# A change to a kernel

A Trainium2 kernel in raw Bass. Each change is traced through the code before it is run; then its result is given, and at the end why.

## The inputs

From the reference program:

~~~python
kernel_name = 'mk_flamingo_gated_d1_seqx_r2_091c78'
~~~

The reference program's inputs, by name, type and shape:

~~~text
x: float32 [16, 256, 512]
ctx_1024: float32 [16, 256, 512]
g_xattn: float32 [1]
g_ffn: float32 [1]
L0_xattn_Wq: float32 [512, 512]
L0_xattn_Wk: float32 [512, 512]
L0_xattn_Wv: float32 [512, 512]
L0_xattn_Wo: float32 [512, 512]
L0_xattn_bo: float32 [512]
L0_ffn_router_w: float32 [512, 8]
L0_ffn_w_gate: float32 [8, 512, 256]
L0_ffn_w_up: float32 [8, 512, 256]
L0_ffn_w_down: float32 [8, 256, 512]
L0_ffn_ws_gate: float32 [512, 512]
L0_ffn_ws_up: float32 [512, 512]
L0_ffn_ws_down: float32 [512, 512]
~~~

## The kernel

This version passes the check below. Parts that the changes do not touch are left out, as marked.

~~~python
from contextlib import ExitStack
from typing import Callable, NamedTuple
import concourse.bass as bass
from concourse import mybir
F32 = mybir.dt.float32
F32R = mybir.dt.float32r
F16 = mybir.dt.float16
BF16 = mybir.dt.bfloat16
I32 = mybir.dt.int32
ALU = mybir.AluOpType
ACT = mybir.ActivationFunctionType
AX = mybir.AxisListType
P = 128
B, S, D = 16, 256, 512
H = 16
DH = D // H
C = D // P
JH = P // DH
T = S // P
# ... lines 20 to 25 left out
BT = BLK // P
FC = F // P
RSQRT_MAGIC = float(0x5F3759DF)
DMA = 16
HATS = 4
class At:
    def __init__(self, r, step, k):
        self.r, self.step, self.k = r, step, k
    def __add__(self, k):
        return At(self.r, self.step, self.k + k)
    def parity(self):
        return self.k % 2
    def over(self, n):
        return At(self.r, self.step // n, self.k // n)
    def times(self, c, plus=0):
        fixed = c * self.k + plus
        return fixed if isinstance(self.r, int) else self.r * (c * self.step) + fixed
def wait(eng, sem, value):
    if not isinstance(value, int) or value > 0:
        eng.wait_ge(sem, value)
def row(view, index):
    v = index.times(1)
    if isinstance(v, int):
        return view[v]
    names = ["o", "p", "t", "d"][: len(view.shape)]
    rest = " ".join(names[2:])
    return view[bass.ds(v, 1)].rearrange(f"o p {rest} -> (o p) {rest}")
# ... lines 53 to 73 left out
class Attended(NamedTuple):
# ... lines 75 to 83 left out
    xt_done: object
# ... lines 85 to 88 left out
class Slots(NamedTuple):
# ... lines 90 to 97 left out
    moments: int
# ... lines 99 to 105 left out
def gated_block(nc, x, ctx_t, g_xattn, g_ffn, wq_t, wk_t, wv_t, wo_t, bo, router, w_gate, w_up, w_down, out):
    with ExitStack() as ctx:
        def sb(name, shape, dt=F32):
            return ctx.enter_context(nc.sbuf_tensor(name, shape, dt))
        ident = sb("ident", [P, P])
        gates, tanh_gates = sb("gates", [P, 2]), sb("tanh_gates", [P, 2])
        x1 = nc.dram_tensor("x1_between", [B * S, D], F32, kind="Internal").ap()
        x1t = nc.dram_tensor("x1_hat_t", [HATS, P, C, S], F32, kind="Internal").ap()
        done = Attended(*(ctx.enter_context(nc.semaphore(n)) for n in Attended._fields))
        with ExitStack() as memory:
            attention_block = attention(nc, ctx, memory, x, ctx_t, g_xattn, g_ffn, wq_t, wk_t, wv_t, wo_t, bo, x1, x1t, done,
                                        ident, gates, tanh_gates)
        start, second = experts(nc, ctx, x1, x1t, done, router, w_gate, w_up, w_down, out, ident, tanh_gates)
        first = attention_block(start)
        with nc.Block() as block:
            @block.sync
            def _(sp):
                first.sync(sp)
                second.sync(sp)
            @block.gpsimd
            def _(pool):
                first.gpsimd(pool)
                second.gpsimd(pool)
            @block.scalar
            def _(act):
                first.scalar(act)
                second.scalar(act)
            @block.vector
            def _(dve):
                first.vector(dve)
                second.vector(dve)
            @block.tensor
            def _(pe):
                first.tensor(pe)
                second.tensor(pe)
def attention(nc, ctx, memory, x, ctx_t, g_xattn, g_ffn, wq_t, wk_t, wv_t, wo_t, bo, x1, x1t, done, ident, gates, tanh_gates):
    def sb(name, shape, dt=F32):
        return memory.enter_context(nc.sbuf_tensor(name, shape, dt))
    def psum(name, shape):
        return memory.enter_context(nc.psum_tensor(name, shape, F32))
    def sem(name):
        return ctx.enter_context(nc.semaphore(name))
    WQ, WK, WV, WO = range(4)
    RAW_ORDER = (WK, WV, WQ, WO)
    HD = D // 2
    N_RAW = len(RAW_ORDER) * 2
    x_hat, x_hat_t = sb("x_hat", [P, T, D]), sb("x_hat_t", [P, C, S])
    x_in = sb("x_in", [P, T, D])
    c_in = sb("c_in", [P, C, S])
    w_parts = [[sb(f"w_{n}{mat}", [P, C, D], F32R) for n in ("hi", "lo")] for mat in (WQ, WK, WV)]
    c_hi, c_lo = sb("c_hi", [P, C, S], F32R), sb("c_lo", [P, C, S], F32R)
# ... lines 157 to 163 stand in the diff
    w_parts.append([sb(f"w_{n}{WO}", [P, C, D], F32R) for n in ("hi", "lo")])
    v_parts.append(sb("v_parts1", [P, T, 3, D], BF16))
    t_hi, t_lo = sb("t_hi", [P, C, S], F32R), sb("t_lo", [P, C, S], F32R)
    with ExitStack() as weights_first:
        raw = [weights_first.enter_context(nc.sbuf_tensor(f"raw{n}", [P, C, HD], F32))[:] for n in range(N_RAW)]
    RING, TURNED, HALVES = 6, 8, 6
    odd = heads_of(1)
    q_parts, k_parts = zip(even, odd)
    probs = [sb(f"probs{i}", [P, 3 * P]) for i in range(RING // 2)]
    halves = [sb(f"halves{i}", [P, 2, 3 * P], F16) for i in range(HALVES // 2)]
    turned = [sb(f"turned{i}", [P, 2, 3, P], F16) for i in range(TURNED // 2)]
    sb("raw_space", [P, P * 2])
    def w_of(part, mat):
        return w_parts[mat][part][:]
    probs += [sb(f"probs{i}", [P, 3 * P]) for i in range(RING // 2, RING)]
    halves += [sb(f"halves{i}", [P, 2, 3 * P], F16) for i in range(HALVES // 2, HALVES)]
    turned += [sb(f"turned{i}", [P, 2, 3, P], F16) for i in range(TURNED // 2, TURNED)]
    Y_LATE = 2
    y = sb("y", [P, Y_LATE + 1, T, D // 2])
    y_sum = sb("y_sum", [P, T * JH, DH])
    mask = sb("mask", [P, 2 * P])
    bias = sb("bias", [P, D])
    x_res = sb("x_res", [P, T, D])
    neg_max = sb("neg_max", [P, H, T])
    row_sum = sb("row_sum", [P, H, T])
    row_inv = sb("row_inv", [P, JH, T])
    stats, mv = sb("stats", [P, T, 6]), sb("mv", [P, T, 2])
    var_eps, shifted = sb("var_eps", [P, T]), sb("shifted", [P, T], I32)
    half_var, rstd, newton = sb("half_var", [P, T]), sb("rstd", [P, T]), sb("newton", [P, T])
    stats2, mv2 = sb("stats2", [P, 6]), sb("mv2", [P, 2])
    var_eps2, shifted2 = sb("var_eps2", [P, 1]), sb("shifted2", [P, 1], I32)
    half_var2, rstd2, newton2 = sb("half_var2", [P, 1]), sb("rstd2", [P, 1]), sb("newton2", [P, 1])
    offset2 = sb("offset2", [P, 1])
    bank = [psum(f"bank{i}", [P, D]) for i in range(2)]
    scores = psum("scores", [P, JH, P + 3 * P])
    sc_ps = [scores[:, j, :] for j in range(JH)]
    y_ps = psum("y_values", [P, T, JH, 2, DH])
    rows_ps = psum("rows_t", [P, D])
    rstd_ps = scores[:, JH - 1, 0:T]
    y_sum_ps = scores[:, 0:T, 0:P].rearrange("p t (h d) -> p t h d", d=DH)
    x1_stored, x1t_stored, x1_made, x_hat_made, hat_t_made, scores_done, o_done, v_done = done[:8]
    q_done, xt_done, c_lo_made, max_made, pv_done, v3_made = done[8:]
    row_chain, guess2_made, pool_chain2 = sem("row_chain"), sem("guess2_made"), sem("pool_chain2")
    rstd2_made, offset2_made, hat_loaded = sem("rstd2_made"), sem("offset2_made"), sem("hat_loaded")
    raw_loaded = [sem(f"raw_loaded{i}") for i in range(2 * C)]
    small_loaded = sem("small_loaded")
    x_loaded, c_loaded, res_loaded = sem("x_loaded"), sem("c_loaded"), sem("res_loaded")
    ident_made, mask_made, bias_made = sem("ident_made"), sem("mask_made"), sem("bias_made")
    pool_chain, rstd_made = sem("pool_chain"), sem("rstd_made")
    res_made = sem("res_made")
    pool_passed, dve_passed, sp_passed = sem("pool_passed"), sem("dve_passed"), sem("sp_passed")
    w_hi_made, tanh_made, c_hi_made = sem("w_hi_made"), sem("tanh_made"), sem("c_hi_made")
    xt_hi_made, q_hi_made, k_hi_made = sem("xt_hi_made"), sem("q_hi_made"), sem("k_hi_made")
    v1_made, v2_made, yt_hi_made = sem("v1_made"), sem("v2_made"), sem("yt_hi_made")
    probs_made, p_hi_made = sem("probs_made"), sem("p_hi_made")
    w_lo_made, guess_made, norm_chain = sem("w_lo_made"), sem("guess_made"), sem("norm_chain")
    xn_made, group_chain = sem("xn_made"), sem("group_chain")
    xt_lo_made, q_lo_made, k_lo_made = sem("xt_lo_made"), sem("q_lo_made"), sem("k_lo_made")
    v_rest_made, p_lo_made = sem("v_rest_made"), sem("p_lo_made")
    yt_lo_made = sem("yt_lo_made")
    y_made, rstd_kept = sem("y_made"), sem("rstd_kept")
    k_done, yt_done, hat_t_done = sem("k_done"), sem("yt_done"), sem("hat_t_done")
    p_turned = [sem(f"p_turned{i}") for i in range(HALVES)]
    p_lo_late = sem("p_lo_late")
    x_v = x.rearrange("(b t p) d -> b p t d", p=P, t=T)
    x1_v = x1.rearrange("(b t p) d -> b p t d", p=P, t=T)
    c_v = ctx_t.rearrange("(c p) (b t) -> b p c t", p=P, b=B)
    w_v = [w.rearrange("(c p) o -> p c o", p=P) for w in (wq_t, wk_t, wv_t, wo_t)]
    PAIR = 2
    def iterations(eng, run):
        for i in range(-1, B + 1):
            run(At(0, 2, i))
    def has(i, ahead):
        return not isinstance(i.r, int) or 0 <= i.k + ahead < B
    def lagging(i, s, lag):
        back = s < lag
        if not has(i, -back):
            return None
        return i + (-1 if back else 0), (s - lag) % H
    LATE_HEADS = H * (B - 2) + 8
    SPLIT_LAG, TURN_LAG, PV_LAG = 1, 2, 9
# ... lines 245 to 252 stand in the diff
    def places(i):
        return First if i.k == -1 else Usual
    Y_SLOTS, Y_EVAC = (8, 10), (9, 11)
    O_SLOTS, O_EVAC = ((12, 13), (14, 15)), (14, 15)
    FIRST_XN_SLOT, BIAS_SLOT = 3, 10
    RES_SLOT, MOMENTS_SLOT, STD_SLOT, HAT_SLOT = 6, 0, 2, 6
    HAT_FIRST, HAT_T_SLOT, HAT_T_EVAC = 4, 13, 14
    def hat_tile(i):
        k = i.k - HAT_FIRST
        return k if 0 <= k < HATS * T else None
    def on_pool(k):
        return k < LATE_HEADS or k % 2 == 1
    def nth(k):
        return sum(on_pool(m) == on_pool(k) for m in range(k))
    def scores_of(k, t):
        return sc_ps[k % JH][:, P:2 * P] if t == 0 else sc_ps[k % JH][:, 2 * P:]
    def probs_of(k, t):
        return probs[k % RING][:, 0:P] if t == 0 else probs[k % RING][:, P:]
    def is_last(i):
        return isinstance(i.r, int) and i.k == B - 1
    def is_tail(b, g):
        return b.k == B - 1 and g >= H // JH - 2
    def is_end(i):
        return isinstance(i.r, int) and i.k == B
    def head(b, h):
        return b.k * H + h
    def phase(i):
        return i.k - (B - 2)
    W_HI_AT, W_LO_AT = {2: 4, 3: 5, 10: 6, 11: 7}, {5: 4, 6: 5, 11: 6, 13: 7}
    def build(start):
        def sync(sp):
            sp.dma_start(c_in[:], c_v[0]).then_inc(c_loaded, DMA)
            for n in range(N_RAW):
# ... lines 286 to 292 stand in the diff
            sp.wait_ge(c_lo_made, 1)
            sp.dma_start(c_in[:], c_v[1]).then_inc(c_loaded, DMA)
            def rows_again(k):
                b, t = k // T, k % T
                sp.wait_ge(x1_stored, DMA * (b + 1))
                wait(sp, hat_t_made, k - 1)
                sp.dma_start(x_hat[:, t, :], x1_v[b][:, t, :]).then_inc(hat_loaded, DMA)
            def store_hat(b):
                sp.wait_ge(hat_t_made, T * (b + 1))
                sp.dma_start(x1t[b], x_hat_t[:]).then_inc(x1t_stored, DMA)
            def turn(k):
                wait(sp, pv_done, k - TURNED + 1)
                sp.sem_inc(sp_passed, 1)
                sp.wait_ge(p_lo_made if on_pool(k) else p_lo_late, nth(k) + 1)
                sp.dma_start(turned[k % TURNED][:].rearrange("p x t q -> p (x t) q"), halves[k % HALVES][:].rearrange("p x k -> p (x k)"),
                             transpose=True).then_inc(p_turned[k % HALVES], DMA)
            def run(i):
                n, o, ln = i + 1, i + -1, i + 2
                k = hat_tile(i + -1)
                for s in range(H):
                    if (bh := lagging(i, s, TURN_LAG)):
                        turn(head(*bh))
                    if s == (2 if is_end(i) else 0) and has(i, -2):
                        sp.wait_ge(x1_made, (i + -2).times(T, T))
                        sp.dma_start(row(x1_v, i + -2), x_res[:]).then_inc(x1_stored, DMA)
                    if s == 2 and k is not None and k % T == T - 1:
                        store_hat(k // T)
                    if s in X_T_LOADS and phase(i) == 0:
                        start.sync(sp, phase(i), X_T_LOADS.index(s))
                    if s == 1 and phase(i) == 2:
                        start.sync(sp, phase(i), 0)
                    if s == RES_LOAD and has(i, -1):
                        wait(sp, x1_stored, o.times(DMA))
                        sp.dma_start(x_res[:], row(x_v, o)).then_inc(res_loaded, DMA)
# ... lines 327 to 335 stand in the diff
                    if s == C_LOAD and has(i, 2) and has(i, 0):
                        sp.wait_ge(c_lo_made, ln.times(1))
                        sp.dma_start(c_in[:], row(c_v, ln)).then_inc(c_loaded, DMA)
            iterations(sp, run)
            sp.wait_ge(x1_made, T * B)
            sp.dma_start(x1_v[B - 1], x_res[:]).then_inc(x1_stored, DMA)
        def gpsimd(pool):
            pool.memset(ident[:], 0.0).then_inc(pool_chain, 1)
            pool.memset(mask[:], 0.0).then_inc(pool_chain, 1)
            pool.wait_ge(pool_chain, 2)
            pool.affine_select(out=ident[:], in_=ident[:], compare_op=ALU.not_equal, fill=1.0, base=0,
                               pattern=[[-1, P]], channel_multiplier=1).then_inc(ident_made, 1)
            pool.affine_select(out=mask[:, P:], in_=mask[:, P:], compare_op=ALU.is_ge, fill=NEG, base=0,
                               pattern=[[-1, P]], channel_multiplier=1).then_inc(mask_made, 1)
            NEWTON, ROW_NEWTON = 11, 12
            def inverse_std(ln):
                pool.wait_ge(guess_made, ln.times(1, 1))
                first = 2 + NEWTON * ln.k
                base = 0 if isinstance(ln.r, int) else ln.r * (NEWTON * ln.step)
                newton_rsqrt(pool, pool_chain, pool_passed, [first, base], rstd[:], half_var[:], newton[:], rstd_made)
            def row_inverse_std(k):
                pool.wait_ge(guess2_made, k + 1)
                newton_rsqrt(pool, pool_chain2, pool_passed, [ROW_NEWTON * k, 0], rstd2[:], half_var2[:], newton2[:], rstd2_made)
                pool.wait_ge(rstd2_made, k + 1)
                pool.tensor_tensor(offset2[:], mv2[:, 0:1], rstd2[:], ALU.mult).then_inc(pool_chain2, 1)
                pool.wait_ge(pool_chain2, ROW_NEWTON * (k + 1))
                pool.tensor_scalar(offset2[:], offset2[:], -1.0, None, ALU.mult).then_inc(offset2_made, 1)
            def context_lo(n):
                pool.wait_ge(c_hi_made, n.times(1, 1))
                pool.tensor_tensor(c_lo[:], c_in[:], c_hi[:].bitcast(F32), ALU.subtract).then_inc(c_lo_made, 1)
            def run(i):
                n, o, ln = i + 1, i + -1, i + 2
                for s in range(H):
                    if (bh := lagging(i, s, SPLIT_LAG)) and on_pool(head(*bh)):
                        k = head(*bh)
                        pool.wait_ge(p_hi_made, k + 1)
                        pool.tensor_tensor(halves[k % HALVES][:, 1, :], probs[k % RING][:], halves[k % HALVES][:, 0, :],
                                           ALU.subtract).then_inc(p_lo_made, 1)
                    if s in places(i).v_split and has(i, 1):
                        t, parts = places(i).v_split.index(s), v_parts[n.parity()]
                        pool.wait_ge(v2_made, n.times(T, t + 1))
                        pool.tensor_tensor(parts[:, t, 2, :], v_rest[t][:], parts[:, t, 1, :], ALU.subtract).then_inc(v3_made, 1)
                    if s == places(i).context and has(i, 2):
                        context_lo(ln)
                    if s == BIAS_SLOT and has(i, 0) and not has(i, -1):
                        pool.wait_ge(small_loaded, 3 * DMA)
                        pool.wait_ge(tanh_made, 1)
                        pool.tensor_scalar(bias[:], bias[:], tanh_gates[:, 0:1], None, ALU.mult).then_inc(bias_made, 1)
                        pool.wait_ge(bias_made, 1)
                    if s == RES_SLOT and has(i, -1):
# ... lines 386 to 392 stand in the diff
                    if phase(i) >= 0:
                        start.gpsimd(pool, phase(i), s)
            context_lo(At(0, 2, 0))
            inverse_std(At(0, 2, 0))
            iterations(pool, run)
        def scalar(act):
            def context_hi(n):
                act.wait_ge(c_loaded, n.times(DMA, DMA))
                wait(act, v_done, n.times(T))
                act.copy(c_hi[:], c_in[:]).then_inc(c_hi_made, 1)
            context_hi(At(0, 2, 0))
            def weights_hi(n):
                act.wait_ge(raw_loaded[n], DMA)
                act.copy(w_of(0, RAW_ORDER[n // 2])[:, :, (n % 2) * HD:(n % 2 + 1) * HD], raw[n]).then_inc(w_hi_made, 1)
            for n in range(4):
                weights_hi(n)
            act.wait_ge(small_loaded, 3 * DMA)
            act.activation(tanh_gates[:], gates[:], ACT.Tanh).then_inc(tanh_made, 1)
            def rows_hi(t, src, made):
                act.copy(t_hi[:, :, t * P:(t + 1) * P], src[:].rearrange("p (c t) -> p c t", c=C)).then_inc(made, 1)
            def normalise_rows(k):
                act.wait_ge(offset2_made, k + 1)
                act.activation(x_hat[:, k % T, :], x_hat[:, k % T, :], ACT.Identity, bias=offset2[:],
                               scale=rstd2[:]).then_inc(x_hat_made, 1)
            def keep_hat(k):
                act.wait_ge(hat_t_done, k + 1)
                wait(act, x1t_stored, DMA * (k // T))
                act.copy(x_hat_t[:, :, k % T * P:(k % T + 1) * P],
                         rows_ps[:].rearrange("p (c t) -> p c t", c=C)).then_inc(hat_t_made, 1)
            def run(i):
                n, o, ln = i + 1, i + -1, i + 2
                for s in range(H):
                    if has(i, 1):
                        if s in places(i).v_evac:
                            t, parts = places(i).v_evac.index(s), v_parts[n.parity()]
                            act.wait_ge(v_done, n.times(T, t + 1))
                            if t == 0:
                                wait(act, pv_done, n.times(H, -H))
                            act.copy(parts[:, t, 0, :], bank[t][:]).then_inc(v1_made, 1)
                        if s in places(i).v_split:
                            t, parts = places(i).v_split.index(s), v_parts[n.parity()]
                            act.wait_ge(v_rest_made, n.times(T, t + 1))
                            act.copy(parts[:, t, 1, :], v_rest[t][:]).then_inc(v2_made, 1)
                        if s in places(i).x_evac:
                            t = places(i).x_evac.index(s)
                            act.wait_ge(xt_done, n.times(T, t + 1))
                            if t == 0:
                                wait(act, q_done, n.times(2))
                                wait(act, o_done, n.times(T, -2 * T))
                            rows_hi(t, rows_ps, xt_hi_made)
                        for slots, hi, done, made in ((places(i).q_evac, q_parts[n.parity()][0], q_done, q_hi_made),
                                                      (K_EVAC, k_parts[n.parity()][0], k_done, k_hi_made)):
                            if s in slots:
                                u = slots.index(s)
                                act.wait_ge(done, n.times(2, u + 1))
                                if u == 0 and n.k == 1:
                                    act.wait_ge(w_lo_made, N_RAW)
                                elif u == 0:
                                    wait(act, scores_done, n.times(H, -H))
                                act.copy(hi[:, PAIR * u:PAIR * (u + 1), :],
                                         bank[u][:].rearrange("p (m t) -> p m t", m=PAIR)).then_inc(made, 1)
                    if s in Y_EVAC and has(i, -1):
                        t = Y_EVAC.index(s)
                        act.wait_ge(yt_done, o.times(T, t + 1))
                        if t == 0 and has(i, 1):
                            act.wait_ge(q_done, n.times(2, 2))
                        elif t == 0:
                            wait(act, o_done, o.times(T))
                        rows_hi(t, rows_ps, yt_hi_made)
                    if (bh := lagging(i, s, SPLIT_LAG)):
                        k = head(*bh)
                        if k >= HALVES:
                            act.wait_ge(p_turned[k % HALVES], DMA * (k // HALVES))
                        act.wait_ge(probs_made, k + 1)
                        act.copy(halves[k % HALVES][:, 0, :], probs[k % RING][:]).then_inc(p_hi_made, 1)
                    if has(i, 0):
                        act.wait_ge(max_made, i.times(H, s + 1))
                        for t in range(T):
                            p = probs_of(head(i, s), t)
                            ins = act.activation(p, p, ACT.Exp, bias=neg_max[:, s, t:t + 1], scale=-1.0,
                                                 accum_out=row_sum[:, s, t:t + 1])
                        ins.then_inc(probs_made, 1)
                    if s == places(i).context and has(i, 2):
                        context_hi(ln)
                    if s in W_HI_AT and not has(i, 0) and has(i, 1):
                        weights_hi(W_HI_AT[s])
                    if s == HAT_SLOT and hat_tile(i) is not None:
                        normalise_rows(hat_tile(i))
                    if s == HAT_T_EVAC and hat_tile(i) is not None:
                        keep_hat(hat_tile(i))
                    if phase(i) >= 0:
                        start.scalar(act, phase(i), s)
            iterations(act, run)
        def vector(dve):
            NORM_STEPS = 2 * T + 2
            PER_GROUP = 2
# ... lines 489 to 495 stand in the diff
                for t in range(T):
                    dve.bn_aggr(mv[:, t, :], stats[:, t, :]).then_inc(norm_chain, 1)
                dve.wait_ge(norm_chain, ln.times(NORM_STEPS, 2 * T))
                dve.tensor_scalar(var_eps[:], mv[:, :, 1], EPS, None, ALU.add).then_inc(norm_chain, 1)
                dve.wait_ge(norm_chain, ln.times(NORM_STEPS, 2 * T + 1))
                dve.tensor_scalar(shifted[:], var_eps[:].bitcast(I32), 1, None,
                                  ALU.logical_shift_right).then_inc(norm_chain, 1)
                dve.tensor_scalar(half_var[:], var_eps[:], -0.5, None, ALU.mult)
                dve.wait_ge(norm_chain, ln.times(NORM_STEPS, 2 * T + 2))
                dve.tensor_scalar(rstd[:].bitcast(I32), shifted[:], -1.0, RSQRT_MAGIC, ALU.mult,
                                  ALU.add).then_inc(guess_made, 1)
            def normalise(ln):
                dve.wait_ge(rstd_made, ln.times(1, 1))
                wait(dve, xn_made, ln.times(T))
# ... lines 510 to 516 stand in the diff
                dve.wait_ge(w_hi_made, n + 1)
                hi, lo = (w_of(k, RAW_ORDER[n // 2])[:, :, (n % 2) * HD:(n % 2 + 1) * HD] for k in range(2))
                dve.tensor_tensor(lo, raw[n], hi.bitcast(F32), ALU.subtract).then_inc(w_lo_made, 1)
            weights_lo(0)
            weights_lo(1)
            statistics(At(0, 2, 0))
            weights_lo(2)
            weights_lo(3)
            dve.wait_ge(mask_made, 1)
            def rows_lo(t, src, made):
                part = slice(t * P, (t + 1) * P)
                dve.tensor_tensor(t_lo[:, :, part], src[:].rearrange("p (c t) -> p c t", c=C),
                                  t_hi[:, :, part].bitcast(F32), ALU.subtract).then_inc(made, 1)
            def close_group(b, g):
                steps = PER_GROUP * (H // JH)
                first, heads = PER_GROUP * g, slice(JH * g, JH * (g + 1))
                dve.wait_ge(pv_done, b.times(H, JH * (g + 1)))
                if b.k == B - 1 and g == H // JH - 1:
                    dve.wait_ge(y_made, H // JH * b.k + g)
                if g in (0, 2):
                    wait(dve, yt_done, b.times(T, -T if g == 0 else 0))
                dve.reciprocal(row_inv[:], row_sum[:, heads, :]).then_inc(group_chain, 1)
                whole = y_sum[:].rearrange("p (t h) d -> p t h d", t=T) if is_tail(b, g) else y_sum_ps
                dve.tensor_reduce(whole, y_ps[:].rearrange("p t h x d -> p t h d x"), AX.X,
                                  ALU.add).then_inc(group_chain, 1)
                dve.wait_ge(group_chain, b.times(steps, first + PER_GROUP))
                part, at = (b.parity(), g * P) if g < 2 else (Y_LATE, (g - 2) * P)
                dve.tensor_tensor(y[:, part, :, at:at + P].rearrange("p t (h d) -> p t h d", d=DH),
                                  whole,
                                  row_inv[:].rearrange("p h t -> p t h").unsqueeze(3).to_broadcast([P, T, JH, DH]),
                                  ALU.mult).then_inc(y_made, 1)
            def residual(o, t):
                dve.wait_ge(o_done, o.times(T, t + 1))
                dve.wait_ge(res_made, o.times(T, t + 1))
                dve.scalar_tensor_tensor(out=x_res[:, t, :], in0=bank[t][:], scalar=tanh_gates[:, 0:1],
                                         in1=x_res[:, t, :], op0=ALU.mult, op1=ALU.add).then_inc(x1_made, 1)
            ROW_STEPS = 4
            def row_moments(k):
                dve.wait_ge(hat_loaded, DMA * (k + 1))
                dve.bn_stats(stats2[:], x_hat[:, k % T, :]).then_inc(row_chain, 1)
                dve.wait_ge(row_chain, ROW_STEPS * k + 1)
                wait(dve, x_hat_made, k)
# ... lines 559 to 568 left out
            def run(i):
                n, o, ln = i + 1, i + -1, i + 2
                for s in range(H):
                    for ahead in MAXIMA[s % JH] if has(i, 0) else ():
# ... lines 573 to 582 left out
                    if has(i, 1):
                        if s in places(i).v_evac:
                            t = places(i).v_evac.index(s)
                            dve.wait_ge(v1_made, n.times(T, t + 1))
                            wait(dve, v3_made, n.times(T, t + 1 - T))
                            dve.tensor_tensor(v_rest[t][:], bank[t][:], v_parts[n.parity()][:, t, 0, :],
                                              ALU.subtract).then_inc(v_rest_made, 1)
                        if s in places(i).x_evac:
                            t = places(i).x_evac.index(s)
                            dve.wait_ge(xt_hi_made, n.times(T, t + 1))
                            rows_lo(t, rows_ps, xt_lo_made)
                        for slots, (hi, lo), hi_made, made in ((places(i).q_evac, q_parts[n.parity()], q_hi_made, q_lo_made),
# ... lines 595 to 601 left out
                    if has(i, -1):
                        if s in Y_EVAC:
                            t = Y_EVAC.index(s)
                            dve.wait_ge(yt_hi_made, o.times(T, t + 1))
                            rows_lo(t, rows_ps, yt_lo_made)
# ... lines 607 to 613 left out
                    if (bh := lagging(i, s, GROUP_LAG)) and bh[1] % JH == 0:
                        close_group(bh[0], bh[1] // JH)
                    if s in W_LO_AT and not has(i, 0) and has(i, 1):
# ... lines 617 to 621 left out
                    if s == places(i).moments and has(i, 2):
                        statistics(ln)
                    if s == FIRST_XN_SLOT and not has(i, 0) and has(i, 1):
                        normalise(n)
                    if s == places(i).normal and has(i, 2):
                        normalise(ln)
                    if s == O_EVAC[1] and has(i, -1):
                        residual(o, 1)
            iterations(dve, run)
        def tensor(pe):
            pe.wait_ge(ident_made, 1)
            PASSES = ((0, 0), (1, 0), (0, 1))
            HALF_CHUNKS = (range(0, C // 2), range(C // 2, C))
            def transpose_rows(chunk, dst):
                for c in range(C):
                    ins = pe.transpose(dst[:, c * P:(c + 1) * P], chunk(c), ident[:])
                return ins
            def y_chunk(b, t, c):
                return y[:, b.parity() if c < 2 else Y_LATE, t, c % 2 * P:(c % 2 + 1) * P]
            def three_pass(dst, stationary, moving, chunks=range(C)):
                for c in chunks:
                    for k, (a, b) in enumerate(PASSES):
                        ins = pe.matmul(dst, stationary[a](c), moving[b](c), start=(c == 0 and k == 0),
                                        stop=(c == C - 1 and k == len(PASSES) - 1))
                return ins
            def weight(mat, lo=0, hi=D):
                return lambda c: w_of(0, mat)[:, c, lo:hi], lambda c: w_of(1, mat)[:, c, lo:hi]
            def rows(hi, lo, part=slice(0, S)):
                return lambda c: hi[:, c, part], lambda c: lo[:, c, part]
            def tile(t):
                return slice(t * P, (t + 1) * P)
            def split(mat, first, halves=2):
                wait(pe, w_lo_made, 2 * RAW_ORDER.index(mat) + halves if first else 0)
            def project(m, mat, src, done):
                ins = three_pass(bank[m // PAIR][:, (m % PAIR) * S:(m % PAIR + 1) * S],
                                 weight(mat, m * P, (m + 1) * P), src)
                if m % PAIR == PAIR - 1:
                    ins.then_inc(done, 1)
            def units(i, s):
                n, o = i + 1, i + -1
                first = isinstance(n.r, int) and n.k == 0
                if has(i, 1):
                    if s in K_SLOTS:
                        m = K_SLOTS.index(s)
                        if m == 0:
                            pe.wait_ge(c_lo_made, n.times(1, 1))
                            split(WK, first, 1)
                        elif m == PAIR:
                            split(WK, first)
                        if m % PAIR == 0 and n.k == 1:
                            pe.wait_ge(q_lo_made, m // PAIR + 1)
                        elif m % PAIR == 0 and n.k == 2:
                            pe.wait_ge(v_rest_made, T * (n.k - 1) + m // PAIR + 1)
                        elif m % PAIR == 0:
                            wait(pe, x1_made, T * (n.k - 3) + m // PAIR + 1)
                        project(m, WK, rows(c_hi, c_lo), k_done)
                    if s in places(i).x:
                        t = places(i).x.index(s)
                        pe.wait_ge(xn_made, n.times(T, t + 1))
                        if t == 0 and hat_tile(i + -1) is not None:
# ... lines 682 to 688 stand in the diff
                            split(WQ, first, 1)
                            pe.wait_ge(xt_lo_made, n.times(T, T))
                        elif m == PAIR:
                            split(WQ, first)
                        if m % PAIR == 0 and first:
                            pe.wait_ge(v_rest_made, m // PAIR + 1)
                        elif m % PAIR == 0:
                            pe.wait_ge(k_lo_made, n.times(2, m // PAIR + 1))
                        project(m, WQ, rows(t_hi, t_lo), q_done)
                    for t in range(T):
                        if s in places(i).v[t]:
                            half = places(i).v[t].index(s)
                            if half == 0 and t == 0:
                                split(WV, first)
                            if half == 0 and first:
                                pe.wait_ge(k_lo_made, t + 1)
                            elif half == 0:
                                pe.wait_ge(q_lo_made, n.times(2, t + 1))
                            ins = three_pass(bank[t][:], rows(c_hi, c_lo, tile(t)), weight(WV), HALF_CHUNKS[half])
                            if half == 1:
                                ins.then_inc(v_done, 1)
                if has(i, -1):
                    if s in Y_SLOTS:
                        t = Y_SLOTS.index(s)
                        if t == 0:
                            pe.wait_ge(y_made, o.times(H // JH, H // JH))
                        if t == 1:
                            pe.wait_ge(yt_lo_made, o.times(T, 1))
                        transpose_rows(lambda c: y_chunk(o, t, c), rows_ps).then_inc(yt_done, 1)
                    for t in range(T):
                        if s in O_SLOTS[t]:
                            half = O_SLOTS[t].index(s)
                            if half == 0 and t == 0:
                                split(WO, isinstance(o.r, int) and o.k == 0)
                                pe.wait_ge(yt_lo_made, o.times(T, T))
                            if half == 0 and has(i, 1):
                                pe.wait_ge(v_rest_made, n.times(T, t + 1))
                            elif half == 0:
                                wait(pe, x1_made, o.times(T, t + 1 - T))
                            ins = three_pass(bank[t][:], rows(t_hi, t_lo, tile(t)), weight(WO), HALF_CHUNKS[half])
                            if half == 1:
                                ins.then_inc(o_done, 1)
            def group_scores(i, g):
# ... lines 732 to 734 left out
                wait(pe, max_made, head(i, JH * g))
                if g == 0 and has(i, 1):
                    pe.wait_ge(xn_made, i.times(T, 2 * T))
                wait(pe, y_made, i.times(H // JH, g - H // JH + 2))
                for n, (a, b) in enumerate(PASSES):
                    for t in range(T):
                        for j in range(JH):
# ... lines 742 to 746 left out
            def group_values(b, g):
# ... lines 748 to 750 left out
                wait(pe, y_made, b.times(H // JH, g))
                for hg in range(JH):
                    h = JH * g + hg
# ... lines 754 to 764 left out
            def run(i):
                for s in range(H):
                    if has(i, 0) and s % JH == 0:
                        group_scores(i, s // JH)
                    if (bh := lagging(i, s, PV_LAG)) and bh[1] % JH == 0:
                        group_values(bh[0], bh[1] // JH)
                    units(i, s)
                    if s == HAT_T_SLOT and hat_tile(i) is not None:
                        k = hat_tile(i)
                        pe.wait_ge(x_hat_made, k + 1)
                        transpose_rows(lambda c: x_hat[:, k % T, c * P:(c + 1) * P], rows_ps).then_inc(hat_t_done, 1)
# ... lines 776 to 780 left out
def experts(nc, ctx, x1, x1t, done, router, w_gate, w_up, w_down, out, ident, tanh_gates):
    def sb(name, shape, dt=F32):
        return ctx.enter_context(nc.sbuf_tensor(name, shape, dt))
    def sem(name):
        return ctx.enter_context(nc.semaphore(name))
# ... lines 786 to 790 left out
    CH, FH = C // 2, F // 2
# ... lines 792 to 805 left out
    q_done, xt_done, c_lo_made, max_made, pv_done, v3_made = done[8:]
    x_t = sb("x_t", [P, GROUPS, C, BLK])
    t_sum = [sb(f"t_sum{i}", [P, CH, BLK]) for i in range(3)]
    w_sums = sb("w_sums", [P, 4, CH, FH])
    g_raw, u_raw = sb("g_raw", [P, C, F]), sb("u_raw", [P, C, F])
    ops_hi, ops_lo = (sb(f"ops_{n}", [P, 2, PARTS, CH, FH], F32R) for n in ("hi", "lo"))
    xo_hi, xo_lo = sb("xo_hi", [P, PARTS, CH, BLK], F32R), sb("xo_lo", [P, PARTS, CH, BLK], F32R)
    with ExitStack() as tables:
        def small(name, shape, dt=F32):
            return tables.enter_context(nc.sbuf_tensor(name, shape, dt))
        r_parts = small("r_parts", [P, 2 * C, 2, E], F32R)
        before = small("before", [P, E, E])
        stats, mv = small("norm_stats", [P, 2, BT, 6]), small("norm_mv", [P, 2, BT, 2])
# ... lines 819 to 826 left out
    R_SUM, R_NEG = slice(C, C + CH), slice(C + CH, 2 * C)
    sb("tables_space", [P, FC * D])
    acc = [sb(f"acc{i}", [P, BT, D]) for i in range(GROUPS)]
# ... lines 830 to 832 left out
    d_raw = sb("d_raw", [P, FC, D])
    logits_t = sb("logits_t", [2 * E, GROUPS * BLK])
    x_rows = sb("x_rows", [P, BT, D])
    d_hi, d_lo = ([sb(f"d_{n}{i}", [P, FC, D], F32R) for i in range(2)] for n in ("hi", "lo"))
# ... lines 837 to 840 left out
    dn_ps = [ctx.enter_context(nc.psum_tensor(f"down{i}", [P, D], F32)) for i in range(2)]
    gu_ps = [ctx.enter_context(nc.psum_tensor(f"gate_up{i}", [P, BLK], F32)) for i in range(4)]
    dn_ps += [ctx.enter_context(nc.psum_tensor(f"down{i}", [P, D], F32)) for i in range(2, RING)]
# ... lines 844 to 932 left out
    def weights_hi(act, j, parts):
        m, which = j // 2, j % 2
        for part in parts:
            if part == W_A:
                act.wait_ge(raw_loaded[which], DMA * (m + 1))
                wait(act, product_done, PARTS * (j - 1))
# ... lines 939 to 945 left out
        which, part_of = j % 2, W_PARTS[part]
# ... lines 947 to 949 left out
    def weights_sums(pool, j):
        which = j % 2
# ... lines 952 to 954 left out
        wait(pool, ops_lo_made, 4 * (j - 1) + W_C2 + 1)
# ... lines 956 to 970 left out
    def statistics(dve, k):
        at, s = NORM_STEPS * (k - GROUPS), k % 2
        dve.wait_ge(x1_loaded[k], DMA)
        for t in range(BT):
            dve.bn_stats(stats[:, s, t, :], x_rows[:, t, :]).then_inc(e_norm_chain, 1)
        dve.wait_ge(e_norm_chain, at + BT)
        wait(dve, e_xn_made, BT * (k - GROUPS - 1))
        for t in range(BT):
            dve.bn_aggr(mv[:, s, t, :], stats[:, s, t, :]).then_inc(e_norm_chain, 1)
        dve.wait_ge(e_norm_chain, at + 2 * BT)
        dve.tensor_scalar(var_eps[:, s], mv[:, s, :, 1], EPS, None, ALU.add).then_inc(e_norm_chain, 1)
# ... lines 982 to 988 left out
    def inverse_std(pool, k):
# ... lines 990 to 993 left out
        pool.tensor_tensor(offset[:, s], mv[:, s, :, 0], rstd[:, s], ALU.mult).then_inc(e_pool_chain, 1)
# ... lines 995 to 1065 left out
        which = j % 2
# ... lines 1067 to 1072 left out
    def products(pe, m, which, some=range(7)):
# ... lines 1074 to 1088 left out
        if 1 in some:
            pe.wait_ge(ops_lo_made, 4 * j + W_C1 + 1)
            wait(pe, sum_made, SUMS * (j - 1) + U2)
# ... lines 1092 to 1097 left out
        if 3 in some:
            wait(pe, sum_made, SUMS * (j - 1) + SUM12)
            operand(T1)
            product(pe, j, P5 - 1)
        if 4 in some:
            pe.wait_ge(ops_lo_made, 4 * j + W_C2 + 1)
            wait(pe, sum_made, SUMS * (j - 1) + SUM21)
# ... lines 1105 to 1115 left out
    def start_sync(sp, phase, part):
        if phase == 0 and part < HATS:
            if part == 0:
                sp.wait_ge(x1t_stored, HATS * DMA)
            elif part == HATS // 2:
                sp.wait_ge(xt_done, T * B)
                sp.wait_ge(c_lo_made, B)
            g, b = divmod(part, 2)
            sp.dma_start(x_t[:, g, :, b * S:(b + 1) * S], x1t[part]).then_inc(x_t_loaded[g], DMA)
# ... lines 1125 to 1128 left out
        elif (phase, part) == (2, 0):
            sp.wait_ge(pv_done, H * (B - 1))
            sp.dma_start(r_w[:, 0:C, :], router.rearrange("(c p) e -> p c e", p=P)).then_inc(r_loaded, DMA)
# ... lines 1132 to 1136 left out
    def start_gpsimd(pool, phase, s):
        if (phase, s) in ((0, 11), (0, 13), (0, 14), (0, 15)):
# ... lines 1139 to 1157 left out
        elif (phase, s) == (2, 2):
            weights_sums(pool, 1)
            pool.wait_ge(r_loaded, DMA)
            pool.tensor_tensor(r_w[:, R_SUM, :], r_w[:, 0:CH, :], r_w[:, CH:C, :], ALU.add).then_inc(r_sums_made, 1)
# ... lines 1162 to 1348 left out
    def vector(dve):
        def rows(q, t):
            dve.wait_ge(ring_done, after("rows", q, t))
            part = slice(t % BT * P, (t % BT + 1) * P)
            dve.tensor_copy(x_t[:, t // BT, :, part],
                            ring("rows", q, t)[:].rearrange("p (c t) -> p c t", c=C)).then_inc(ring_read, 1)
# ... lines 1355 to 1501 left out
    def tensor(pe):
        def rows(q, t):
            dst = ring("rows", q, t)
            pe.wait_ge(e_xn_made, TILES * (q - 1) + t + 1)
            wait(pe, ring_read, free("rows", q, t))
            for c in range(C):
# ... lines 1508 to 1510 left out
        def logits(q, g):
# ... lines 1512 to 1517 left out
            wait(pe, ring_read, free("logits", q, g))
# ... lines 1519 to 1531 left out
        def down(m, g):
# ... lines 1533 to 1535 left out
            for t in range(BT):
                use = "down", m, BT * g + t
                wait(pe, ring_read, free(*use))
# ... lines 1539 to 1572 left out
def kernel(**inputs):
# ... lines 1574 to 1581 left out
    arrays = {
        "x": a["x"].reshape(B * S, D),
        "ctx_t": lay(a["ctx_1024"].reshape(B * S, D).T),
# ... lines 1585 to 1598 left out
    out = nc.dram_tensor("out_0", (B * S, D), F32, kind="ExternalOutput").ap()
    gated_block(nc, **aps, out=out)
    result = run_bass_kernel_spmd(nc, [{f"in_{k}": v for k, v in arrays.items()}], core_ids=[0])
    return result.results[0]["out_0"].reshape(B, S, D)
~~~

## The check

Each version is built for the chip and then run in the instruction-level simulator with its race detector on. The run must end, and the outputs must be finite and agree with the reference within bounds. A version can fail by a data race, a semaphore race, a deadlock, NaN or inf, wrong values, a read of memory that it has not written, or a refusal by the build. The simulator fills memory that was never written with NaN and refuses most reads of bytes that still belong to an earlier tile.

## Change 1, to the kernel above

~~~diff
--- before.py
+++ after.py
@@ -157,7 +157,10 @@
     def heads_of(i):
         return [[sb(f"{name}_{part}{i}", [P, C, S], F32R) for part in ("hi", "lo")] for name in ("q", "k")]
     even = heads_of(0)
-    sb("experts_space", [P, 2 * JH * C * S - D])
+    x_odd = sb("x_odd", [P, T, D])
+    sb("experts_space", [P, 2 * JH * C * S - D - T * D])
+    def x_of(n):
+        return x_in if n.k % 2 else x_odd
     v_rest = [sb("v_rest0", [P, D])]
     v_parts = [sb("v_parts0", [P, T, 3, D], BF16)]
     v_rest.append(sb("v_rest1", [P, D]))
@@ -245,8 +248,8 @@
     GROUP_LAG = PV_LAG + 1
     MAXIMA = ((0, 1, 2, 3), (), (), ())
     X_T_LOADS = (1, 4, 6, 8)
-    RES_LOAD, X_LOAD, C_LOAD, GATE_LOAD, ROWS_LOAD = 2, 3, 9, 12, 13
-    LN_SLOT, XN_SLOT = 6, 13
+    X_LOAD, RES_LOAD, C_LOAD, GATE_LOAD, ROWS_LOAD = 1, 2, 9, 12, 13
+    LN_SLOT, NEWTON_SLOT, XN_SLOT = 3, 5, 13
     K_SLOTS, K_EVAC = (0, 1, 2, 3), (2, 4)
     Usual = Slots((0, 2), (1, 3), (4, 5, 6, 7), (6, 8), ((8, 9), (10, 11)), (10, 12), (11, 13), 12, LN_SLOT, XN_SLOT)
     First = Slots((5, 6), (6, 7), (8, 9, 10, 11), (10, 12), ((4, 5), (6, 7)), (6, 8), (7, 9), 8, 8, 12)
@@ -286,7 +289,7 @@
                 src = w_v[RAW_ORDER[n // 2]][:, :, (n % 2) * HD:(n % 2 + 1) * HD]
                 sp.dma_start(raw[n], src).then_inc(raw_loaded[n], DMA)
                 if n == 1:
-                    sp.dma_start(x_in[:], x_v[0]).then_inc(x_loaded, DMA)
+                    sp.dma_start(x_of(At(0, 2, 0))[:], x_v[0]).then_inc(x_loaded, DMA)
                     sp.dma_start(gates[:, 0:1], g_xattn.partition_broadcast(P)).then_inc(small_loaded, DMA)
                     sp.dma_start(gates[:, 1:2], g_ffn.partition_broadcast(P)).then_inc(small_loaded, DMA)
                     sp.dma_start(bias[:], bo.partition_broadcast(P)).then_inc(small_loaded, DMA)
@@ -327,9 +330,9 @@
                     if s == ROWS_LOAD and hat_tile(i + 1) is not None:
                         rows_again(hat_tile(i + 1))
                     if s == X_LOAD and has(i, 2):
-                        sp.wait_ge(xt_done, ln.times(T))
-                        sp.dma_start(x_in[:], row(x_v, ln)).then_inc(x_loaded, DMA)
-                    if s == X_LOAD and phase(i) == 2:
+                        wait(sp, xt_done, ln.times(T, -T))
+                        sp.dma_start(x_of(ln)[:], row(x_v, ln)).then_inc(x_loaded, DMA)
+                    if s == 3 and phase(i) == 2:
                         start.sync(sp, phase(i), 1)
                     if s == GATE_LOAD and phase(i) == 0:
                         start.sync(sp, phase(i), len(X_T_LOADS))
@@ -386,7 +389,7 @@
                         pool.wait_ge(res_loaded, o.times(DMA, DMA))
                         for t in range(T):
                             pool.tensor_tensor(x_res[:, t, :], x_res[:, t, :], bias[:], ALU.add).then_inc(res_made, 1)
-                    if s == places(i).moments and has(i, 2):
+                    if s == (NEWTON_SLOT if i.k >= 0 else places(i).moments) and has(i, 2):
                         inverse_std(ln)
                     if s == STD_SLOT and hat_tile(i) is not None:
                         row_inverse_std(hat_tile(i))
@@ -489,7 +492,7 @@
             def statistics(ln):
                 dve.wait_ge(x_loaded, ln.times(DMA, DMA))
                 for t in range(T):
-                    dve.bn_stats(stats[:, t, :], x_in[:, t, :]).then_inc(norm_chain, 1)
+                    dve.bn_stats(stats[:, t, :], x_of(ln)[:, t, :]).then_inc(norm_chain, 1)
                 dve.wait_ge(norm_chain, ln.times(NORM_STEPS, T))
                 wait(dve, xn_made, ln.times(T))
                 dve.sem_inc(dve_passed, 1)
@@ -510,7 +513,7 @@
                 dve.tensor_copy(rstd_ps, rstd[:]).then_inc(rstd_kept, 1)
                 dve.wait_ge(rstd_kept, ln.times(1, 1))
                 for t in range(T):
-                    dve.scalar_tensor_tensor(out=x_in[:, t, :], in0=x_in[:, t, :], scalar=mv[:, t, 0:1],
+                    dve.scalar_tensor_tensor(out=x_of(ln)[:, t, :], in0=x_of(ln)[:, t, :], scalar=mv[:, t, 0:1],
                                              in1=rstd_ps[:, t:t + 1].to_broadcast([P, D]), op0=ALU.subtract,
                                              op1=ALU.mult).then_inc(xn_made, 1)
             def weights_lo(n):
@@ -682,7 +685,7 @@
                             pe.wait_ge(hat_t_made, hat_tile(i + -1) + 1)
                         if t == 1:
                             pe.wait_ge(xt_lo_made, n.times(T, 1))
-                        transpose_rows(lambda c: x_in[:, t, c * P:(c + 1) * P], rows_ps).then_inc(xt_done, 1)
+                        transpose_rows(lambda c: x_of(n)[:, t, c * P:(c + 1) * P], rows_ps).then_inc(xt_done, 1)
                     if s in places(i).q:
                         m = places(i).q.index(s)
                         if m == 0:
~~~

### Trace

1. The hunks in order.
 - Allocation: adds `x_odd` [P, T, D] F32, 4 KiB per partition, and shrinks `experts_space` by `T * D`; adds `x_of(n)`, which selects by `n.k % 2`.
 - Slots: `X_LOAD` 3 to 1; `LN_SLOT` 6 to 3; new `NEWTON_SLOT` 5.
 - Sync preamble: the load of batch 0 goes to `x_of(At(0, 2, 0))`, semaphore `x_loaded`.
 - Sync loop: the wait on `xt_done` falls from `ln.times(T)` to `ln.times(T, -T)`; the destination is `x_of(ln)`; the phase 2 start is pinned to slot 3.
 - Pool: `inverse_std(ln)` moves to slot 5 for `i.k >= 0`.
 - Vector: `statistics` and `normalise` use `x_of(ln)`.
 - Tensor: the transposes read `x_of(n)`.

2. Names and selection. `iterations` makes `At(0, 2, i)`, so `k` is the true batch number and `times` returns integers. Batch 0 uses `x_odd`, batch 1 `x_in`, batch 2 `x_odd`, and batch 15 `x_in`. The name is inverted, but every site calls the same function: load `x_of(ln)`, statistics `x_of(ln)`, normalise with its own argument, transpose `x_of(n)`. For batch 0 all give `x_odd`, so the bytes are written by the DMA before the first read. The lambda in `transpose_rows` is consumed at once. Operands remain F32 SBUF, as legal as those of `x_in`.

3. Layout. With T = 2 and D = 512, `x_odd` has 1024 floats. `experts_space` was 2·4·4·256 − 512 = 7680 floats and becomes 6656; 1024 + 6656 = 7680. Later addresses stay put and the total does not grow.

4. Does an expert tensor overwrite `x_odd` too early? The gap exists so expert tensors can share those bytes late in attention. The printed calls to `start.*` require `phase(i) >= 0`, that is i ≥ 14. The last use of `x_odd` is batch 14, transposed at i = 13 in slots 0 and 2. ACT passes `act.wait_ge(xt_done, n.times(T, t + 1))` = 30 at i = 13, and DVE then passes `xt_hi_made`. Pool work at i = 14 follows ACT through `p_hi_made`. SP turns wait on `p_lo_made` or `p_lo_late`, after later ACT work. Batch 15 in `x_in` still meets the expert load's guard `sp.wait_ge(xt_done, T * B)`. Exactly which expert tensor covers the gap is left out, but the order holds for any write from i = 14 on those engines.

5. Is the data reuse protected by the weaker wait? Load `ln` waits for `xt_done >= 2*ln - 2`, meaning batch `ln - 2` has been transposed.
 - i = -1, ln = 1: value 0, so the helper `if not isinstance(value, int) or value > 0` emits no wait; `x_in` has no earlier user.
 - i = 0, ln = 2: waits for 2; batch 0 has left `x_odd`.
 - i = 6, ln = 8: waits for 14; batch 6 has left.
 - i = 13, ln = 15: waits for 28; batch 13 has left.
 The transposes themselves waited for `xn_made`, so the DVE reads and writes of the old batch precede too. The buffer bytes are safe.

6. Are the counts on `x_loaded` still safe? All x loads share this one semaphore, and `statistics` waits by total: `dve.wait_ge(x_loaded, ln.times(DMA, DMA))`, so 16 for batch 0 and 32 for batch 1. Formerly load 1 waited for `xt_done >= 2`, which required batch 0 normalised, hence its 16 increments observed.
 Now SP runs: load 0 at `n == 1`; remaining raw loads; `sp.wait_ge(c_lo_made, 1)`; the second `c_in` load; then i = -1. At slots 0 and 1 `lagging` returns None, since neither batch -1 nor -2 exists, and `has(i, -2)` is false. At slot 1 load 1 issues with no `xt_done` wait.

7. Does `c_lo_made >= 1` order load 0 before load 1? Its increment is Pool's `context_lo(At(0, 2, 0))`, which waits for `c_hi_made`; ACT's `context_hi` waits for `c_loaded >= 16` and no positive `v_done`. Pool before that only makes `ident` and `mask`. Nothing in this chain waits on `x_loaded`. So load 0 can still be in flight when load 1 is issued.
 Does the same queue order them? The Trainium skill, DMA: Bandwidth & Descriptors, says that a DMA's 16 increments come from engines finishing independently, and that two DMAs in flight on one semaphore can let a wait pass before the earlier one has landed. Thus DVE's wait for 16 can be met by, say, 12 increments of load 0 and 4 of load 1. `bn_stats` on `x_odd` would then read bytes not proven landed.

8. Does it recur? At i = 0 load 2 waits only for `xt_done >= 2`, which proves batch 0, not load 1; DVE's wait for 32 before `statistics(At(0, 2, 1))` at i = -1, slot 8, is not in that chain, because both batch 0 transposes depend on `normalise` at slot 3 and `rows_lo` at slot 6. So loads 1 and 2 are unordered as well. In a middle trip, i = 6, SP's turns at slots 0 and 1 concern heads 14 and 15 of batch 5; their scores' maxima come from DVE at i = 5, slot 12, after `statistics` of batch 7 at slot 3. There the loads are ordered. The fault belongs to the first trips.

9. Moved slots. DVE `statistics(ln)` at slot 3 precedes Pool at slot 5, then DVE `normalise(ln)` at slot 13; Pool waits for `guess_made`, made by statistics. SP's load at slot 1 needs transposes of the batch before last, finished an iteration earlier. No cycle appears. `row_inverse_std` uses its own `pool_chain2`, and at slot 2 it still precedes `inverse_std`. For i = -1 Pool uses `places(i).moments` = 8, as DVE does.

10. Weighing. Allocation, buffer reuse and slot order hold. The removed wait also served to separate increments of `x_loaded`. Without it, the first wait for 16 can be met by two different DMAs, an unordered pair that is there by construction; a stale read is only its possible consequence. The forecast is a semaphore race on `x_loaded` at the very start.

Verdict before the run: it fails with a semaphore race (chance of passing: 6 in 100).

### Result

The version failed with a semaphore race.

~~~text
SemaphoreRace: DVE (I-7986) waits for semaphore $129 x_loaded >= 16, which can be met by SP (I-55) (incremented it to 16) and also by SP (I-67) (incremented it to 32): on hardware the wait may pass after either.
~~~

## Trying a fix

Steps 6 and 7 found this: DVE I-7986 is batch 0's wait for `x_loaded >= 16`; SP I-55 is load 0 (count 16), and I-67 is load 1 (count 32). SP must see load `ln - 1` complete before issuing load `ln`, which also covers step 8's pair.

~~~diff
--- before.py
+++ after.py
@@ -332,4 +332,5 @@
                     if s == X_LOAD and has(i, 2):
                         wait(sp, xt_done, ln.times(T, -T))
+                        sp.wait_ge(x_loaded, ln.times(DMA))
                         sp.dma_start(x_of(ln)[:], row(x_v, ln)).then_inc(x_loaded, DMA)
                     if s == 3 and phase(i) == 2:
~~~

Load 1 now follows a wait for 16, load 2 one for 32, and load 15 one for 240, so an uncounted increment always comes after the counted ones. The earlier loads need nothing later from SP, so no cycle appears. Two buffers, early slots and the space total stay. The remaining risk is a hidden overlap of `x_odd` with a left-out expert tensor, or a disturbed order from the moved slots. Chance of passing: 88 in 100.

The patched version passed the check.

The pass confirms that waiting for the previous load's full count orders loads 0 and 1 and step 8's pair. It cures the fault, though "SP must see load `ln - 1` complete" is too strong: one semaphore per buffer would also separate the counts. The patch gives up having two x loads in flight, and SP's later work waits too. The moved slots were not tested alone, and nothing was run on a chip.

## Why change 1 failed

The deciding rule is from the Trainium skill's DMA page: engines finish independently, so two DMAs in flight on one semaphore can let a wait pass early. Before the change, `sp.wait_ge(xt_done, ln.times(T))` meant that the previous batch was already transposed, hence its load already waited for. That page measured stale reads, so on a chip `bn_stats` could read stale bytes (not run for this kernel).

The trace in hindsight. The forecast was right, and step 7 decided it. Step 8 has one slip, "both batch 0 transposes depend on `normalise` at slot 3 and `rows_lo` at slot 6": the `xt_lo_made` wait stands under `if t == 1`, so only the second needs `rows_lo`. Its conclusion survives, since `xt_done >= 2` comes before `statistics` of batch 1 at slot 8. Step 2 goes too far with "so the bytes are written by the DMA before the first read": choosing the same buffer at every site only gives the DMA and the reads the same bytes, and step 7 shows that the wait for 16 did not prove that they had landed. Step 4 leans on left-out expert allocations. The patched version keeps `x_odd`, the weaker `xt_done` wait and slots 3 and 5, so its pass supports steps 3 to 5 and step 9 in the simulator, with the added wait in place.

To carry over. When a second buffer lets a DMA start earlier by weakening a wait, check whether that wait also kept two loads on one counting semaphore apart, starting with the first trips where the wait's value is 0.
